# A change to a kernel

A Trainium2 kernel in raw Bass. Each change is traced through the code before it is run; then its result is given, and at the end why.

## The inputs

From the reference program:

~~~python
kernel_name = 'mk_xattn_ffn_d2_seqx_r4_875f87'
~~~

The reference program's inputs, by name, type and shape:

~~~text
x: float32 [8, 256, 256]
ctx_1024: float32 [8, 256, 256]
mask_BxSxS2_bf0: bool [8, 256, 256]
L0_xattn_Wq: float32 [256, 256]
L0_xattn_Wk: float32 [256, 256]
L0_xattn_Wv: float32 [256, 256]
L0_xattn_Wout: float32 [256, 256]
L0_xattn_b_out: float32 [256]
L0_ffn_Wg: float32 [256, 16]
L0_ffn_bg: float32 [16]
L0_ffn_bias: float32 [16]
L0_ffn_W1: float32 [16, 256, 512]
L0_ffn_b1: float32 [16, 512]
L0_ffn_W2: float32 [16, 512, 256]
L0_ffn_b2: float32 [16, 256]
L1_xattn_Wq: float32 [256, 256]
L1_xattn_bq: float32 [256]
L1_xattn_Wk: float32 [256, 256]
L1_xattn_bk: float32 [256]
L1_xattn_Wv: float32 [256, 256]
L1_xattn_bv: float32 [256]
L1_xattn_Wo: float32 [256, 256]
L1_xattn_bo: float32 [256]
L1_ffn_ln_g: float32 [256]
L1_ffn_ln_b: float32 [256]
L1_ffn_Wr: float32 [256, 7]
L1_ffn_W1: float32 [7, 256, 1024]
L1_ffn_W3: float32 [7, 256, 1024]
L1_ffn_W2: float32 [7, 1024, 256]
L1_ffn_W1s: float32 [256, 1024]
L1_ffn_W3s: float32 [256, 1024]
L1_ffn_W2s: float32 [1024, 256]
~~~

## The kernel

This version passes the check below. Parts that the changes do not touch are left out, as marked.

~~~python
from contextlib import ExitStack, contextmanager
import numpy as np
import concourse.bass as bass
from concourse import mybir
F32 = mybir.dt.float32
F32R = mybir.dt.float32r
BF16 = mybir.dt.bfloat16
I32 = mybir.dt.int32
U32 = mybir.dt.uint32
U8 = mybir.dt.uint8
ALU = mybir.AluOpType
ACT = mybir.ActivationFunctionType
AX = mybir.AxisListType
P = 128
B, S, D = 8, 256, 256
T = B * S
NT = T // P
TPB = S // P
DC = D // P
H = 16
DK = D // H
# ... lines 22 to 24 left out
STACK_Q = (0, 0, 0, 1, 1, 2)
STACK_K = (0, 1, 2, 0, 1, 0)
KS = len(STACK_Q) * DK
G = 4
KT = KS + 2 * G
NG = H // G
ROWS = P // G
MASKED = -1e30
# ... lines 33 to 58 left out
def alloc(nc, ctx):
    def sb(name, shape, dt=F32):
        return ctx.enter_context(nc.sbuf_tensor(name, shape, dt))
# ... lines 62 to 66 left out
    m["identb"] = sb("identb", [P, P], BF16)
    m["ones"] = sb("ones", [P, P], BF16)
    m["before"] = sb("before", [P, P], BF16)
    m["minus"] = sb("minus", [P, G, S], BF16)
    m["gate"] = sb("gate", [P, 2, NT])
    m["slot"] = sb("slot", [P, 2, NT], U32)
    m["slot_back"] = sb("slot_back", [P, 2, NT], U32)
    m["place"] = sb("place", [P, 2 * NT])
    m["count"] = sb("count", [P, P])
    m["lane_of"] = sb("lane_of", [P, 1])
    m["tile_of"] = sb("tile_of", [P, NT])
    m["block_expert"] = sb("block_expert", [P, NB0], I32)
    return m
LAST_ROWS = slice((B - 1) * TPB, NT)
def primed(eng, *signals):
    for s in signals:
        eng.sem_inc(s, 1)
def done(n):
    return n + 2
def before(n):
    return n + 1
def store_parts(eng, parts_dram, w, n, parts, stored):
    dst = parts_dram[w, bass.ds(n, 1)].rearrange("n a c p s -> p (n a c) s")
    eng.dma_start(dst, parts.rearrange("p a c s -> p (a c) s")).then_inc(stored, 16)
def load_stack(eng, stack, j, parts_dram, w, n, loaded, only=range(PARTS)):
    for r, part in enumerate((STACK_Q, STACK_K)[w]):
        if part not in only:
            continue
        src = parts_dram[w, bass.ds(n, 1), part].rearrange("n c (d h) s -> d (n c) (h s)", h=HPC)
        eng.dma_start(stack[r * DK:(r + 1) * DK, j].rearrange("d (c h) s -> d c (h s)", h=HPC), src).then_inc(loaded, 16)
def lead(eng, signal, n):
    eng.sem_inc(signal, n)
def free(u):
    return u + 1
def ready(u, n=0):
    return u + 1 + n
def attend_block(nc, m, a, layer, W, parts_dram, vals, fill, ctxT, x=None, masks=None, ye=None, constants=False, ahead=None, router=None):
    causal = masks is not None
    KINDS = (1, 0)
    biased = "bq" in W
    ctx = ExitStack()
    with ctx:
        def sb(name, shape, dt=F32):
            return ctx.enter_context(nc.sbuf_tensor(f"{name}_{layer}", shape, dt))
        signal = ctx.enter_context(signals(nc, m["resting"]))
        def sem(name):
            return signal(f"{name}_{layer}")
        pool_stepped, pool_splits = sem("pool_stepped"), [0]
        measured = sem("measured")
        def sems(name, n=2):
            return [sem(f"{name}{j}") for j in range(n)]
        RING = 2
        if ahead is None:
            wk, wv, wq, wo = (sb(n, [P, DC, D]) for n in ("wk", "wv", "wq", "wo"))
            bo = sb("bo", [P, D])
            cst = sb("cst", [P, 2, DC, S])
        else:
            wk, wv, wq, wo, bo, bias, bvb, cst = (ahead[n] for n in ("wk", "wv", "wq", "wo", "bo", "bias", "bvb", "cst"))
# ... lines 125 to 130 stand in the diff
        share = sb("share", [P, 2, TPB, G])
        on = sb("on", [P, 2, TPB, H, DK])
        oT = sb("oT", [P, DC, S])
        stats = sb("stats", [P, TPB, 6])
        mv = sb("mv", [P, TPB, 2])
        row_stats = sb("row_stats", [P, NT + 2 * TPB, 6])
        mean_var = sb("mean_var", [P, NT + 2 * TPB, 2])
        spread = sb("spread", [P, NT])
        bits = sb("bits", [P, NT])
        near = sb("near", [P, NT])
        rstd = sb("rstd", [P, NT])
        offset = sb("offset", [P, NT])
        warm = sb("warm", [P, 1])
        h = sb("h", [P, 2, TPB, D])
        hT = sb("hT", [P, 2, DC, S])
        full = sb("full", [P, 2, len(KINDS), DC, S])
        rest = sb("rest", [P, len(KINDS), DC, S])
        parts = sb("cut", [P, 2, len(KINDS), PARTS, DC, S], BF16)
        if ye is not None:
            back = sb("back", [P, B, TPB, 2, D])
# ... lines 151 to 156 stand in the diff
        ps = ctx.enter_context(nc.psum_tensor(f"att_ps_{layer}", [P, 8, 512], F32))
        SB, TB, OB, MB, XB = 0, 2, 4, 6, 7
        wo_loaded, bo_loaded, bo_joined, zeros_stored = sem("wo_loaded"), sem("bo_loaded"), sem("bo_joined"), sem("zeros_stored")
        wq_loaded, wk_loaded, wv_loaded = sem("wq_loaded"), sem("wk_loaded"), sem("wv_loaded")
        v_cleared, piece_ready, pieces_stored = sem("v_cleared"), sem("piece_ready"), sems("pieces_stored", PARTS)
        x_loaded, ctx_loaded, flags_loaded = sems("x_loaded", 3), sems("ctx_loaded"), sems("flags_loaded")
        back_loaded = sems("back_loaded")
        shut_ready, later_ready, keys_set = sem("shut_ready"), sem("later_ready"), sem("keys_set")
        spread_ready, root_ready = sem("spread_ready"), sem("root_ready")
        var_ready, root_made = sem("var_ready"), sem("root_made")
        ident_ready, minus_ready, identb_ready = sem("ident_ready"), sem("minus_ready"), sem("identb_ready")
        h_ready, h_turned, hT_ready = sem("h_ready"), sem("h_turned"), sem("hT_ready")
        made = [sem("q_made"), sem("k_made")]
        taken = [sem("q_taken"), sem("k_taken")]
        v_made, v_taken = sem("v_made"), sem("v_taken")
        parts_ready = [sem("q_parts_ready"), sem("k_parts_ready")]
        parts_stored, stacks_loaded = sems("parts_stored"), sems("stacks_loaded")
        v_ready = sem("v_ready")
        scored, reduced = sem("scored"), sem("reduced")
        top_ready, top_turned, row_ready = sem("top_ready"), sem("top_turned"), sem("row_ready")
        scoredT, exped, valued, o_ready = sem("scoredT"), sem("exped"), sem("valued"), sem("o_ready")
        o_turned, normed = sem("o_turned"), sem("normed")
        all_turned, all_taken = sem("all_turned"), sem("all_taken")
        out_made, out_taken = sem("out_made"), sem("out_taken")
        block = ctx.enter_context(nc.Block())
        AHEAD = 2 * H
        FEED, NORM = 2, 3
        MAGIC = 0x5F3759DF
        SLOTS = {0: ("k", 0), 1: ("k", 1), 3: ("rows", 0), 5: ("all", 0), 7: ("q", 0), 8: ("q", 1),
                 10: ("out", 0), 11: ("out", 1), 13: ("v", 0), 14: ("v", 1)}
        TAKEN = {2: "k", 4: "rows", 6: "all", 9: "q", 15: "v"}
        H_SLOTS = (0, 1)
        UNITS = [(0, 0, 4), (1, 0, 2), (1, 2, 2)] if causal else [(t, x, 2) for t in range(TPB) for x in (0, 2)]
        NU = len(UNITS)
        WIDE = S + P if causal else 2 * S
        def keys(qt):
            return (qt + 1) * P if causal else S
        def first_q(kt):
            return kt * P if causal else 0
        def after(at):
            n, j, r, g = at
            return (n, j, r, g + 1) if g + 1 < NG else (n + 1, 1 - j, r + j, 0)
        def prior(at):
            n, j, r, g = at
            return (n, j, r, g - 1) if g else (n - 1, 1 - j, None, NG - 1)
        def group(at):
            return at[0] * NG + at[3]
        def unit_bank(at, u):
            return SB + (at[3] * NU + u) % RING
        def fed(n):
            return not isinstance(n, int) or n + FEED < B
        def normed_ahead(n):
            return not isinstance(n, int) or n + NORM < B
        def batches(eng, batch):
            batch(0, 0, 0, True, False)
            with eng.Fori(0, (B - NORM - 1) // 2) as i:
                batch(2 * i + 1, 1, i, False, False)
                batch(2 * i + 2, 0, i + 1, False, False)
            for n in range(B - NORM, B):
                batch(n, n % 2, n // 2, False, n == B - 1)
        def by_query(at):
            return ps[:, OB + at[3] % 2, S:2 * S].rearrange("p (t x r) -> p t x r", t=TPB, x=G)
        def early(f):
            return isinstance(f, int) and f < FEED
# ... lines 221 to 227 stand in the diff
            return fed(n)
        def xres_tile(n, t):
            return m["xres"][:, bass.ds(n * TPB + t, 1), :].rearrange("p a d -> p (a d)")
        def split(eng, f, w):
            j, at = f % 2, KINDS.index(w)
            whole, r, pt = full[:, j, at], rest[:, at], parts[:, j, at]
            eng.wait_ge(taken[w], f + 1)
            if f >= 2:
                eng.wait_ge(parts_stored[j], 16 * len(KINDS) * (f // 2))
            first = eng.tensor_copy(pt[:, 0], whole)
            eng.drain()
            eng.tensor_tensor(r, whole, pt[:, 0], ALU.subtract)
            eng.drain()
            second = eng.tensor_copy(pt[:, 1], r)
            eng.drain()
            third = eng.tensor_tensor(pt[:, 2], r, pt[:, 1], ALU.subtract)
            if f == 0 and w == 0:
                first.then_inc(piece_ready, 1)
                second.then_inc(piece_ready, 1)
            third.then_inc(parts_ready[w], 1)
        def split_stepwise(pool, f, w):
            j, at = f % 2, KINDS.index(w)
            whole, r, pt = full[:, j, at], rest[:, at], parts[:, j, at]
            step = 3 * (pool_splits[0] + 1)
            pool_splits[0] += 1
            pool.wait_ge(taken[w], f + 1)
            if f >= 2:
                pool.wait_ge(parts_stored[j], 16 * len(KINDS) * (f // 2))
            pool.tensor_copy(pt[:, 0], whole).then_inc(pool_stepped, 1)
            pool.wait_ge(pool_stepped, step - 2)
            pool.tensor_tensor(r, whole, pt[:, 0], ALU.subtract).then_inc(pool_stepped, 1)
            pool.wait_ge(pool_stepped, step - 1)
            pool.tensor_copy(pt[:, 1], r).then_inc(pool_stepped, 1)
            pool.wait_ge(pool_stepped, step)
            pool.tensor_tensor(pt[:, 2], r, pt[:, 1], ALU.subtract).then_inc(parts_ready[w], 1)
        def masks_of(f):
            return flags[:].rearrange("p w (b k) -> p w b k", b=B)[:, :, f].rearrange("p w (t k) -> p w t k", t=TPB)
        def close(eng, f):
            eng.wait_ge(flags_loaded[f >= FEED], 16 * 2)
            eng.tensor_scalar(shut[:, :, f], masks_of(f), MASKED, None, ALU.mult)
            eng.drain()
            eng.tensor_tensor(shut[:, :, f], shut[:, :, f], later[:], ALU.add).then_inc(shut_ready, 1)
        def rows_back(eng, f):
            for loaded in back_loaded:
                eng.wait_ge(loaded, 16 * TPB * (f + 1))
        def stats_at(f, ring, t):
            return NT + ring[0] * TPB + t if ring else f * TPB + t
        def root(eng, f, n):
            def of(ap, lo=f * TPB):
                return ap[:, lo:lo + n * TPB]
            at = stats_at(f, (f % 2,) if ye is not None and f >= NORM else None, 0)
            y, off, a = of(rstd), of(offset), of(near)
            newton(eng, y, of(mean_var[:, :, 1], at), of(spread), of(bits), a)
            eng.tensor_tensor(a, of(mean_var[:, :, 0], at), y, ALU.mult)
            eng.drain()
            return eng.tensor_scalar(off, a, -1.0, None, ALU.mult)
        def newton(eng, y, var, nh, b, a):
            eng.tensor_scalar(nh, var, LN_EPS, None, ALU.add)
# ... lines 286 to 289 left out
            eng.tensor_scalar(y.bitcast(I32), b, -0.5, float(MAGIC), ALU.mult, ALU.add)
            for _ in range(3):
# ... lines 292 to 296 left out
                eng.tensor_scalar(a, a, 1.5, None, ALU.add)
# ... lines 298 to 301 left out
        def _(sp):
# ... lines 303 to 315 left out
            if x is not None:
# ... lines 317 to 322 left out
                if causal:
# ... lines 324 to 336 left out
            def first_queries():
# ... lines 338 to 341 left out
                for part in range(PARTS):
                    sp.wait_ge(pieces_stored[part], 16)
                    load_stack(sp, qs, 0, parts_dram, 0, 0, stacks_loaded[0], (part,))
# ... lines 345 to 356 left out
            if causal:
# ... lines 358 to 372 left out
        def _(pool):
# ... lines 374 to 385 left out
            def values(n):
# ... lines 387 to 389 left out
                for t in range(TPB):
                    to = v[:, n % 2, t, :, 0:DK]
                    if biased:
                        last = pool.tensor_tensor(to, vals[:, n * TPB + t], bvb[:].rearrange("p (h d) -> p h d", h=H), ALU.add)
# ... lines 394 to 396 left out
            def join_bias(f):
                pool.wait_ge(h_ready, f + 1)
                xt = m["xres"][:, f * TPB:(f + 1) * TPB]
                pool.tensor_tensor(xt, xt, bo[:].unsqueeze(1).to_broadcast([P, TPB, D]), ALU.add).then_inc(bo_joined, 1)
# ... lines 401 to 403 left out
            if constants:
# ... lines 405 to 409 left out
                for part in range(2):
                    pool.drain()
                    last = pool.affine_select(out=m["minus"][:], in_=m["minus"][:], compare_op=ALU.not_equal, fill=-1.0,
                                              base=-(KS + part * G), pattern=[[-1, G], [0, S]], channel_multiplier=1)
                last.then_inc(minus_ready, 1)
                pool.tensor_copy(m["identb"][:], m["ident"][:]).then_inc(identb_ready, 1)
            if causal:
                pool.memset(later[:], 0.0)
                pool.drain()
                for t in range(TPB):
                    pool.affine_select(out=later[:, 0, t], in_=later[:, 0, t], compare_op=ALU.is_ge, fill=MASKED,
                                       base=t * P, pattern=[[-1, S]], channel_multiplier=1)
                    last = pool.affine_select(out=later[:, 1, t], in_=later[:, 1, t], compare_op=ALU.is_ge, fill=MASKED,
# ... lines 423 to 439 left out
                gather(NORM)
            if causal:
                pool.wait_ge(shut_ready, 1)
                close(pool, 1)
            if ahead is None:
                pool.wait_ge(bo_loaded, 16)
            join_bias(0)
            join_bias(1)
            if ye is not None:
                split_stepwise(pool, 1, 0)
            if fill:
                pool.memset(zeros[:], 0.0)
                pool.drain()
            for n in range(B):
                f = n + FEED
                coming = n + NORM + 1
                if ye is not None and coming < B:
                    gather(coming, (0,))
                if n + 1 < B:
                    values(n + 1)
                if ye is not None and coming < B:
                    gather(coming, (1,))
                if fed(n):
                    if ye is not None:
                        split_stepwise(pool, f, 1)
                    else:
                        split(pool, f, 1)
                    join_bias(f)
                if ye is not None and normed_ahead(n) or n == 0:
                    pool.wait_ge(spread_ready, n + 1)
                    root(pool, n + NORM, 1 if ye is not None else B - NORM).then_inc(root_ready, 1)
                if fed(n):
                    split(pool, f, 0)
                    if causal:
                        close(pool, f)
                clear_rows(n)
            pool.wait_ge(measured, 1)
            known = slice(0, LAST_ROWS.start)
            newton(pool, m["rstd"][:, known], m["mv"][:, known, 1], spread[:, known], bits[:, known], near[:, known])
            if fill:
                pool.wait_ge(zeros_stored, 16 * len(fill) * B)
        @block.vector
        def _(dve):
            lead(dve, reduced, RING)
            lead(dve, normed, 2)
            lead(dve, out_taken, 1)
            def combine(f, t, c):
                xt = xres_tile(f, t)
                dve.scalar_tensor_tensor(out=xt, in0=back[:, bass.ds(f, 1), t, c, :].rearrange("p a d -> p (a d)"),
                                         scalar=m["gate"][:, c, bass.ds(f * TPB + t, 1)], in1=xt, op0=ALU.mult, op1=ALU.add)
            def moments(f, t, ring=None):
                dve.bn_stats(row_stats[:, stats_at(f, ring, t), :], xres_tile(f, t))
            def averages(f, ring=None):
                for t in range(TPB):
                    last = dve.bn_aggr(mean_var[:, stats_at(f, ring, t), :], row_stats[:, stats_at(f, ring, t), :])
                return last
# ... lines 496 to 501 stand in the diff
                g = at[3]
                tp, pt = tops_at(g), top_parts[:, g % 2]
                floor = FLOOR if causal else -3e38
                dve.drain()
                dve.tensor_scalar(pt[:, :, 0], tp, floor, None, ALU.max)
                dve.drain()
                dve.scalar_tensor_tensor(out=pt[:, :, 1], in0=tp, scalar=floor, in1=pt[:, :, 0], op0=ALU.max, op1=ALU.subtract).then_inc(top_ready, 1)
            def normalize(at):
                n, j, r, g = at
                dve.wait_ge(o_turned, ready(group(at)))
                sums, dst = by_query(at)[:, :, :, DK], share[:, g % 2]
                if causal:
                    dve.tensor_scalar(dst, sums, 1e-30, None, ALU.max)
                    dve.drain()
                    dve.reciprocal(dst, dst)
                else:
                    dve.reciprocal(dst, sums)
                dve.drain()
                dve.tensor_tensor(on[:, j, :, g * G:(g + 1) * G, :], by_query(at)[:, :, :, 0:DK],
                                  dst.unsqueeze(3).to_broadcast([P, TPB, G, DK]), ALU.mult).then_inc(normed, 1)
            def residual(n):
                dve.wait_ge(bo_joined, n + 1)
                dve.wait_ge(out_made, n + 1)
                xt = m["xres"][:, bass.ds(n * TPB, TPB), :]
                dve.tensor_tensor(xt, xt, ps[:, XB, :].rearrange("p (t d) -> p t d", t=TPB), ALU.add).then_inc(out_taken, 1)
            def statistics(n, t):
                dve.bn_stats(stats[:, t, :], xres_tile(n, t))
            def aggregate(n):
                dve.drain()
                for t in range(TPB):
                    dve.bn_aggr(mv[:, t, :], stats[:, t, :])
                dve.drain()
                moved = dve.tensor_copy(m["mv"][:, bass.ds(n * TPB, TPB), :], mv[:])
                if isinstance(n, int) and n == B - 2:
                    moved.then_inc(measured, 1)
            def set_keys(j):
                for g in range(NG):
                    last = dve.tensor_copy(ks[KS:KT, j, g * G:(g + 1) * G, :], m["minus"][KS:KT])
                last.then_inc(keys_set, 1)
            def batch(n, j, r, first, last):
                f = n + NORM
                gathered = ye is not None and normed_ahead(n)
                for g in range(NG):
                    at = (n, j, r, g)
                    more, started = not (last and g == NG - 1), not (first and g == 0)
                    for u in range(NU):
                        if g == 0 and u == 0 and gathered:
                            rows_back(dve, f)
                            dve.wait_ge(root_ready, f - 1)
                        if more:
                            reduce(after(at), u)
                        if g == 0 and gathered:
                            t, c = u % TPB, u // TPB
                            if u == TPB:
                                dve.drain()
                            combine(f, t, c)
# ... lines 558 to 580 left out
                    if g == 1 and first and ye is None:
                        dve.drain()
                        for i in range(NORM, B):
                            closing = averages(i)
                        closing.then_inc(spread_ready, 1)
                    if g == 3 and not first:
                        aggregate(n - 1)
            def prepare(f, n, k):
                for i in range(f, f + n):
                    if ye is not None:
                        rows_back(dve, i)
                        for c in range(2):
                            if c:
                                dve.drain()
                            for t in range(TPB):
                                combine(i, t, c)
                        dve.drain()
                    else:
                        dve.wait_ge(x_loaded[i > 0], 16)
                    for t in range(TPB):
                        moments(i, t)
                dve.drain()
                for i in range(f, f + n):
                    averages(i)
                dve.drain()
                some = slice(f * TPB, (f + n) * TPB)
                dve.tensor_scalar(spread[:, some], mean_var[:, some, 1], LN_EPS, None, ALU.add).then_inc(var_ready, 1)
                dve.wait_ge(root_made, k)
                dve.reciprocal(rstd[:, some], rstd[:, some])
                dve.drain()
                dve.scalar_tensor_tensor(out=offset[:, some], in0=mean_var[:, some, 0], scalar=-1.0, in1=rstd[:, some],
                                         op0=ALU.mult, op1=ALU.mult).then_inc(root_ready, 1)
            if ye is not None:
                dve.memset(v[:], 1.0).then_inc(v_cleared, 1)
                set_keys(0)
                set_keys(1)
                split(dve, 0, 1)
                prepare(0, 1, 1)
                split(dve, 1, 1)
                split(dve, 0, 0)
                prepare(1, 1, 2)
                prepare(NORM - 1, 1, 3)
            else:
                prepare(0, 1, 1)
                split(dve, 0, 1)
                prepare(1, NORM - 1, 2)
                split(dve, 0, 0)
                if constants:
                    dve.wait_ge(minus_ready, 1)
                set_keys(0)
                if causal:
                    dve.wait_ge(later_ready, 1)
                    close(dve, 0)
                split(dve, 1, 1)
            for u in range(NU):
                reduce((0, 0, 0, 0), u)
# ... lines 637 to 643 stand in the diff
            for t in range(TPB):
                statistics(B - 1, t)
            aggregate(B - 1)
        @block.scalar
        def _(act):
            lead(act, exped, RING)
            def norm_rows(f, j, t):
                if t == 0:
                    if ye is not None:
                        act.wait_ge(root_ready, f + 1)
                    elif isinstance(f, int):
                        act.wait_ge(root_ready, (1, 2, 2, 3)[min(f, NORM)])
                    else:
                        act.wait_ge(root_ready, 3)
                    if not (isinstance(f, int) and f < 2):
                        act.wait_ge(h_turned, f - 1)
                i = bass.ds(f * TPB + t, 1)
                last = act.activation(h[:, j, t, :], xres_tile(f, t), ACT.Identity, scale=rstd[:, i], bias=offset[:, i])
                if t == TPB - 1:
                    last.then_inc(h_ready, 1)
            def take_turned(f, j):
                act.wait_ge(h_turned, f + 1)
                if not (isinstance(f, int) and f < 2):
                    act.wait_ge(made[0], f - 1)
                act.activation(hT[:, j].rearrange("p c s -> p (c s)"), ps[:, place(f, OB), :], ACT.Copy).then_inc(hT_ready, 1)
            def take_whole(f, j, w):
                bank, to = place(f, (TB, SB)[w]), full[:, j, KINDS.index(w)]
                act.wait_ge(made[w], f + 1)
                if not (isinstance(f, int) and f < 2):
                    act.wait_ge(parts_ready[w], f - 1)
                if biased:
                    for c in range(DC):
                        last = act.activation(to[:, c, :], ps[:, bank, c * S:(c + 1) * S], ACT.Identity, bias=bias[:, w, c:c + 1])
                else:
                    last = act.activation(to.rearrange("p c s -> p (c s)"), ps[:, bank, :], ACT.Copy)
                last.then_inc(taken[w], 1)
            def take_values(f):
                act.wait_ge(v_made, f + 1)
                act.activation(vals[:, bass.ds(f * TPB, TPB), :, :],
                               ps[:, place(f, OB), :].rearrange("p (t h d) -> p t h d", t=TPB, h=H), ACT.Copy).then_inc(v_taken, 1)
            def take(at):
                g = at[3]
                act.wait_ge(valued, ready(group(at), 2))
                act.wait_ge(normed, free(group(at)))
                act.activation(o[:, g % 2], ps[:, OB + g % 2, 0:S], ACT.Copy).then_inc(o_ready, 1)
            def take_all(n):
                act.wait_ge(all_turned, n + 1)
                act.activation(oT[:].rearrange("p c s -> p (c s)"), ps[:, XB, :], ACT.Copy).then_inc(all_taken, 1)
            def take_unit(n, j, slot):
                kind, f = TAKEN.get(slot), n + FEED
                if kind is None or not comes(n, kind):
                    return
                if kind == "k":
                    take_whole(f, j, 1)
                elif kind == "rows":
                    take_turned(f, j)
# ... lines 700 to 705 left out
            def batch(n, j, r, first, last):
                for g in range(NG):
                    at = (n, j, r, g)
                    act.wait_ge(top_turned, ready(group(at)))
                    act.activation(qs[KS:KT, j, g * G:(g + 1) * G, :], ps[KS:KT, TB, 0:S].unsqueeze(1).to_broadcast([2 * G, G, S]),
                                   ACT.Copy).then_inc(row_ready, 1)
                    if not (first and g == 0):
                        take(prior(at))
                    act.wait_ge(valued, free(group(at)))
                    for x0 in range(G):
                        slot = g * G + x0
                        take_unit(n, j, slot)
                        act.wait_ge(scoredT, ready(n * H + slot, AHEAD))
                        act.activation(probs[:, g % 2, x0, 0:WIDE], ps[:, TB + x0 % RING, 0:WIDE], ACT.Exp, scale=DK ** -0.5).then_inc(exped, 1)
                        if slot in H_SLOTS and fed(n):
                            norm_rows(n + FEED, j, H_SLOTS.index(slot))
# ... lines 722 to 731 left out
            square_root(0, 1, 1)
            for f in range(FEED):
                if ye is None and f:
                    take_whole(f, f, 1)
                for t in range(TPB):
                    norm_rows(f, f, t)
                if ye is None and f == 0:
                    take_whole(f, f, 1)
                take_turned(f, f)
                if f and ye is not None:
                    square_root(NORM - 1, 1, 3)
                    act.activation(warm[:], offset[:, 0:1], ACT.Exp)
                take_whole(f, f, 0)
                if f == 0:
                    square_root(1, 1 if ye is not None else NORM - 1, 2)
                if ye is None:
                    take_values(f)
            if ye is None:
                act.activation(warm[:], offset[:, 0:1], ACT.Exp)
            batches(act, batch)
            take((B - 1, 1, None, NG - 1))
            take_all(B - 1)
        @block.tensor
        def _(pe):
            lead(pe, valued, 2)
            lead(pe, scoredT, AHEAD)
            def turn_rows(f, j):
                pe.wait_ge(h_ready, f + 1)
                for t in range(TPB):
                    for c in range(DC):
                        last = pe.transpose(ps[:, place(f, OB), c * S + t * P:c * S + (t + 1) * P], h[:, j, t, c * P:(c + 1) * P], m["ident"][:])
                last.then_inc(h_turned, 1)
            def make_queries(f, j, dh):
                if dh == 0:
                    pe.wait_ge(hT_ready, f + 1)
                for c in range(DC):
                    last = pe.matmul(ps[:, place(f, TB), dh * S:(dh + 1) * S], wq[:, c, dh * P:(dh + 1) * P], hT[:, j, c, :],
                                     start=c == 0, stop=c == DC - 1)
                if dh == DC - 1:
                    last.then_inc(made[0], 1)
            def make_keys(f, j, r, dh):
                if dh == 0:
                    pe.wait_ge(ctx_loaded[j], 16 * (r + 1))
                for c in range(DC):
                    last = pe.matmul(ps[:, place(f, SB), dh * S:(dh + 1) * S], wk[:, c, dh * P:(dh + 1) * P], cst[:, j, c, :],
                                     start=c == 0, stop=c == DC - 1)
                if dh == DC - 1:
                    last.then_inc(made[1], 1)
            def make_values(f, j, t):
                for c in range(DC):
                    last = pe.matmul(ps[:, place(f, OB), t * D:(t + 1) * D], cst[:, j, c, t * P:(t + 1) * P], wv[:, c, :],
                                     start=c == 0, stop=c == DC - 1)
                if t == TPB - 1:
                    last.then_inc(v_made, 1)
            def score(at, u):
                n, j, r, g = at
# ... lines 788 to 802 stand in the diff
            def turn_tops(at):
                n, j, r, g = at
                pe.wait_ge(top_ready, ready(group(at)))
                pe.wait_ge(exped, free(n * H + g * G))
                for t in range(TPB):
                    last = pe.matmul(ps[KS:KT, TB, t * P:(t + 1) * P], top_parts[:, g % 2, t].rearrange("p a g -> p (a g)"),
                                     m["identb"][:], start=True, stop=True, tile_position=(0, KS))
                last.then_inc(top_turned, 1)
            def scoreT(at, x0):
                n, j, r, g = at
# ... lines 813 to 818 stand in the diff
                col = 0
                for kt in range(TPB):
                    q0 = first_q(kt)
                    out = ps[:, TB + x0 % RING, col:col + S - q0]
                    col += S - q0
                    last = pe.matmul(out, ks[:, j, hd, kt * P:(kt + 1) * P], qs[:, j, hd, q0:S], start=True, stop=not causal)
                    if causal:
                        last = pe.matmul(out, m["identb"][:], closed(n, 1, kt, q0, S), start=False, stop=True)
                last.then_inc(scoredT, 1)
            def value(at):
                n, j, r, g = at
                if g == 0:
                    pe.wait_ge(v_ready, n + 1)
                pe.wait_ge(normed, free(group(at)))
                pe.wait_ge(exped, ready(n * H + g * G + G - 1, RING))
                for kt in range(TPB):
                    q0 = first_q(kt)
                    for x0 in range(G):
                        last = pe.matmul(ps[x0 * ROWS:(x0 + 1) * ROWS, OB + g % 2, q0:S], v[:, j, kt, g * G + x0, :],
                                         probs[:, g % 2, x0, kt * S:kt * S + S - q0], start=kt == 0, stop=kt == TPB - 1,
                                         tile_position=(0, x0 * ROWS))
                last.then_inc(valued, 1)
            def turn_o(at):
                g = at[3]
                pe.wait_ge(o_ready, ready(group(at)))
                for t in range(TPB):
                    last = pe.transpose(ps[:, OB + g % 2, S + t * P:S + (t + 1) * P], o[:, g % 2, t * P:(t + 1) * P], m["ident"][:])
                last.then_inc(o_turned, 1)
            def turn_all(n, j):
                pe.wait_ge(normed, ready(n * NG + NG - 1, 2))
                for c in range(DC):
                    for t in range(TPB):
                        last = pe.transpose(ps[:, XB, c * S + t * P:c * S + (t + 1) * P],
                                            on[:, j, t].rearrange("p h d -> p (h d)")[:, c * P:(c + 1) * P], m["ident"][:])
                last.then_inc(all_turned, 1)
            def project(n, t):
                if t == 0:
                    pe.wait_ge(all_taken, n + 1)
                for c in range(DC):
                    last = pe.matmul(ps[:, XB, t * D:(t + 1) * D], oT[:, c, t * P:(t + 1) * P], wo[:, c, :], start=c == 0, stop=c == DC - 1)
                if t == TPB - 1:
                    last.then_inc(out_made, 1)
            def feed(n, j, r, slot):
                if slot not in SLOTS or not comes(n, SLOTS[slot][0]):
                    return
                kind, half = SLOTS[slot]
                f = n + FEED
                first = isinstance(n, int) and n == 0
                if kind == "k":
                    if half == 0:
                        pe.wait_ge(v_taken, f)
                    make_keys(f, j, r + 1, half)
                elif kind == "rows":
                    pe.wait_ge(taken[1], f + 1)
                    turn_rows(f, j)
                elif kind == "all":
# ... lines 875 to 894 left out
            def batch(n, j, r, first, last):
                for g in range(NG):
                    at = (n, j, r, g)
                    more, started = not (last and g == NG - 1), not (first and g == 0)
                    def score_next(u):
                        if more and u < NU:
                            score(after(at), u)
                    if first and g == NG - 1 and ahead is None:
                        pe.wait_ge(wo_loaded, 16)
                    score_next(0)
                    turn_tops(at)
                    if started:
                        value(prior(at))
                    score_next(1)
                    scoreT(at, 0)
                    feed(n, j, r, g * G)
                    if ye is not None and first and g == 0:
                        pe.wait_ge(taken[0], FEED)
                    scoreT(at, 1)
                    score_next(2)
                    feed(n, j, r, g * G + 1)
                    if started:
                        turn_o(prior(at))
                    scoreT(at, 2)
                    score_next(3)
                    feed(n, j, r, g * G + 2)
                    scoreT(at, 3)
                    feed(n, j, r, g * G + 3)
# ... lines 923 to 962 left out
            batches(pe, batch)
# ... lines 964 to 970 left out
def route_block(nc, m, layer, E, a, hall, router, shared=None, biases=None, rows=None, W=None, ctxT=None, ahead=None):
    ctx = ExitStack()
    with ctx:
        def sb(name, shape, dt=F32):
            return ctx.enter_context(nc.sbuf_tensor(f"{name}_r{layer}", shape, dt))
# ... lines 976 to 1014 left out
        ps = ctx.enter_context(nc.psum_tensor(f"route_ps_{layer}", [P, 8, 512], F32))
        TB, LB, RB, CB, WB = 0, 2, 4, 5, 6
# ... lines 1017 to 1148 left out
        def _(dve):
            dve.tensor_scalar(m["rstd"][:, LAST_ROWS], m["mv"][:, LAST_ROWS, 1], LN_EPS, None, ALU.add).then_inc(var_ready, 1)
            dve.wait_ge(w_loaded, loads)
            if not capped:
                dve.tensor_tensor(bias[:, 0], bias[:, 0], bias[:, 1], ALU.add)
                dve.drain()
            def norm(n):
# ... lines 1156 to 1163 left out
                if capped:
# ... lines 1165 to 1167 left out
                    last = dve.tensor_tensor(hall[:, n * TPB:(n + 1) * TPB], hn[:, n], lng[:, 1].unsqueeze(1).to_broadcast([P, TPB, D]), ALU.add)
# ... lines 1169 to 1171 left out
            def pick_two(q):
# ... lines 1173 to 1182 left out
                else:
                    dve.tensor_tensor(logits[:, tiles], made, over_tiles(bias[:, 0]), ALU.add).then_inc(logits_taken, 1)
                dve.drain()
                src = logits
                for c in range(2):
# ... lines 1188 to 1194 left out
                    else:
                        dve.drain()
                        then(dve.scalar_tensor_tensor(out=left[:, tiles], in0=pick[:, 0, tiles], scalar=MASKED, in1=logits[:, tiles],
                                                      op0=ALU.mult, op1=ALU.add))
# ... lines 1199 to 1214 left out
            then(dve.tensor_reduce(counted[:], pick[:, 0].rearrange("p t e -> p e t"), AX.X, ALU.add))
            dve.tensor_copy(firsts[:], counted[:]).then_inc(firsts_ready, 1)
            if capped:
                dve.tensor_tensor(work[:], over_all(rise[:]), picks, ALU.mult)
                dve.drain()
                then(dve.tensor_reduce(home[:], work[:], AX.X, ALU.add))
            else:
                dve.wait_ge(totals_made, 1)
                then(dve.tensor_reduce(load[:], ps[:, CB, 0:TQ * E].rearrange("p (t e) -> p e t", t=TQ), AX.X, ALU.add))
                then(dve.tensor_tensor(full[:], load[:].unsqueeze(2).to_broadcast([P, E, NT]), steps[:].unsqueeze(1).to_broadcast([P, E, NT]), ALU.is_gt))
                then(dve.tensor_reduce(nblk[:], full[:], AX.X, ALU.add))
                then(dve.tensor_tensor(cum[:], nblk[:].unsqueeze(1).to_broadcast([P, E, E]), upto[:], ALU.mult))
                then(dve.tensor_reduce(last_blk[:], cum[:], AX.X, ALU.add))
# ... lines 1228 to 1230 left out
            then(dve.tensor_scalar(m["gate"][:, 0], e2[:], 1.0, None, ALU.add))
# ... lines 1232 to 1235 left out
            if capped:
                then(dve.tensor_tensor(work[:], ranks, picks, ALU.mult))
                then(dve.tensor_reduce(pos[:], work[:], AX.X, ALU.add))
                then(dve.tensor_scalar(kept[:], pos[:], float(CAP), None, ALU.is_lt))
                then(dve.scalar_tensor_tensor(out=slotf[:], in0=home[:], scalar=float(CAP), in1=pos[:], op0=ALU.mult, op1=ALU.add))
# ... lines 1241 to 1244 left out
                then(dve.tensor_scalar(kept[:], kept[:], -OUT_OF_RANGE, OUT_OF_RANGE, ALU.mult, ALU.add))
                then(dve.tensor_tensor(slotf[:], slotf[:], kept[:], ALU.add))
                dve.tensor_copy(m["slot"][:].rearrange("p c t -> p (c t)"), slotf[:])
            else:
                then(dve.tensor_tensor(work[:], ranks, over_all(base[:]), ALU.add))
                then(dve.tensor_tensor(work[:], work[:], picks, ALU.mult))
                then(dve.tensor_reduce(pos[:], work[:], AX.X, ALU.add))
# ... lines 1252 to 1254 left out
                then(dve.tensor_reduce(owner[:], past[:], AX.X, ALU.add))
                then(dve.tensor_scalar(owner[:], owner[:], float(E - 1), None, ALU.min))
                dve.tensor_copy(m["block_expert"][:], owner[:])
def experts0_block(nc, m, a, rows, ye, b1, b2, b_loaded):
    ctx = ExitStack()
    with ctx:
        def sb(name, shape, dt=F32):
            return ctx.enter_context(nc.sbuf_tensor(f"{name}_e0", shape, dt))
# ... lines 1263 to 1281 left out
        ps = ctx.enter_context(nc.psum_tensor("e0_ps", [P, 8, 512], F32))
        XB, HB, YB, OB = 0, 2, 4, 6
# ... lines 1284 to 1319 left out
        def _(act):
            lead(act, hid_ready, 2)
            for k in range(0, 2 * NT, MARKS):
                some = slice(k, k + MARKS)
                act.wait_ge(blocks_marked, k // MARKS + 1)
                act.activation(tokens[:, some, 0], in_block[:, some], ACT.Identity, scale=m["lane_of"][:]).then_inc(lanes_ready, 1)
# ... lines 1326 to 1352 left out
        def _(dve):
# ... lines 1354 to 1358 left out
            dve.tensor_scalar(shifted[:], place[:], -(P - 1) / 2, 1.0 / P, ALU.add, ALU.mult)
            dve.drain()
            dve.tensor_scalar(blk[:], shifted[:], ROUNDER, None, ALU.add)
# ... lines 1362 to 1364 left out
            dve.scalar_tensor_tensor(out=lane[:], in0=blk[:], scalar=-float(P), in1=place[:], op0=ALU.mult, op1=ALU.add)
# ... lines 1366 to 1378 left out
            dve.scalar_tensor_tensor(out=owner[:], in0=ps[:, OB, NB0:2 * NB0], scalar=float(P), in1=carried[:],
                                     op0=ALU.mult, op1=ALU.add).then_inc(owners_ready, 1)
# ... lines 1381 to 1386 left out
            def take_sums(i, j):
# ... lines 1388 to 1391 left out
                dve.tensor_tensor(y[:, j], ps[:, YB + j % 2, 0:D], b2[:, bass.ds(e, 1), :].rearrange("p a d -> p (a d)"),
                                  ALU.add).then_inc(y_ready, 1)
# ... lines 1394 to 1451 left out
def experts1_block(nc, m, a, hall, xe, ye, out, sw, sw_loaded):
    ctx = ExitStack()
    with ctx:
        def sb(name, shape, dt=F32):
            return ctx.enter_context(nc.sbuf_tensor(f"{name}_e1", shape, dt))
# ... lines 1457 to 1474 left out
        ps = ctx.enter_context(nc.psum_tensor("e1_ps", [P, 8, 512], F32))
        AB, BB, YB, XB = 0, 2, 4, 7
# ... lines 1477 to 1636 left out
        def _(dve):
# ... lines 1638 to 1656 left out
            def shared_joins(lot, lo, hi):
                xt = m["xres"][:, lot.tiles[lo]:lot.tiles[lo] + hi - lo].rearrange("p n d -> p (n d)")
                return dve.tensor_tensor(xt, xt, ps[:, YB + lo // 2:YB + hi // 2].rearrange("p b f -> p (b f)"), ALU.add)
            def routed_join(tiles):
                for c in range(2):
                    for t in tiles:
                        xt = m["xres"][:, t]
                        dve.scalar_tensor_tensor(out=xt, in0=back[:, t, c], scalar=m["gate"][:, c, t:t + 1], in1=xt, op0=ALU.mult, op1=ALU.add)
# ... lines 1665 to 1805 left out
            def sb(scope, name, shape, dt=F32):
                return scope.enter_context(nc.sbuf_tensor(f"{name}_ahead", shape, dt))
# ... lines 1808 to 1859 left out
~~~

## The check

Each version is built for the chip and then run in the instruction-level simulator with its race detector on. The run must end, and the outputs must be finite and agree with the reference within bounds. A version can fail by a data race, a semaphore race, a deadlock, NaN or inf, wrong values, a read of memory that it has not written, or a refusal by the build. The simulator fills memory that was never written with NaN and refuses most reads of bytes that still belong to an earlier tile.

## Change 1, to the kernel above

~~~diff
--- before.py
+++ after.py
@@ -125,6 +125,7 @@
         qs, ks = sb("qs", [KT, 2, H, S], BF16), sb("ks", [KT, 2, H, S], BF16)
         stacks = (qs, ks)
         top_parts = sb("top_parts", [P, 2, TPB, 2, G], BF16)
+        row_tops = sb("row_tops", [P, 2, TPB, G])
         probs = sb("probs", [P, 2, G, TPB * S])
         v = sb("v", [P, 2, TPB, H, ROWS])
         o = sb("o", [P, 2, S])
@@ -151,6 +152,7 @@
         if fill:
             zeros = sb("zeros", [P, 2048])
         if causal:
+            closed_scores = sb("closed_scores", [P, TPB, G, S], BF16)
             shut = sb("shut", [P, 2, B, TPB, S], BF16)
             flags = sb("flags", [P, 2, B * TPB * S], U8)
             later = sb("later", [P, 2, TPB, S], BF16)
@@ -221,7 +223,7 @@
         def place(f, bank):
             return bank + f if early(f) else XB
         def tops_at(g):
-            return ps[:, MB, (g % 2) * TPB * G:(g % 2 + 1) * TPB * G].rearrange("p (t x) -> p t x", t=TPB)
+            return row_tops[:, g % 2]
         def comes(n, kind):
             if kind in ("all", "out"):
                 return not (isinstance(n, int) and n == 0)
@@ -496,6 +498,16 @@
             def reduce(at, u):
                 qt, x0, heads = UNITS[u]
                 dve.wait_ge(scored, ready(group(at) * NU + u))
+                if causal:
+                    if at[3] == 0 and u == 0:
+                        dve.wait_ge(shut_ready, at[0] + 1)
+                    for x1 in range(heads):
+                        col = x1 * 512 // heads
+                        last = dve.tensor_tensor_reduce(out=closed_scores[:, qt, x0 + x1, 0:keys(qt)], in0=ps[:, unit_bank(at, u), col:col + keys(qt)],
+                                                        in1=shut[:, 0, at[0], qt, 0:keys(qt)], scale=1.0, scalar=MASKED, op0=ALU.add, op1=ALU.max,
+                                                        accum_out=tops_at(at[3])[:, qt, x0 + x1:x0 + x1 + 1])
+                    last.then_inc(reduced, 1)
+                    return
                 src = ps[:, unit_bank(at, u), :].rearrange("p (h k) -> p h k", h=heads)[:, :, 0:keys(qt)]
                 dve.tensor_reduce(tops_at(at[3])[:, qt, x0:x0 + heads], src, AX.X, ALU.max).then_inc(reduced, 1)
             def tops(at):
@@ -637,7 +649,11 @@
             tops((0, 0, 0, 0))
             if ye is None:
                 split(dve, 1, 0)
-            batches(dve, batch)
+            if causal:
+                for n in range(B):
+                    batch(n, n % 2, n // 2, n == 0, n == B - 1)
+            else:
+                batches(dve, batch)
             normalize((B - 1, 1, None, NG - 1))
             residual(B - 1)
             dve.drain()
@@ -788,15 +804,11 @@
                 qt, x0, heads = UNITS[u]
                 if g == 0 and u == 0:
                     pe.wait_ge(stacks_loaded[j], 16 * len(STACK_Q) * 2 * (r + 1))
-                    if causal:
-                        pe.wait_ge(shut_ready, n + 1)
                 pe.wait_ge(reduced, free(group(at) * NU + u))
                 for x1 in range(heads):
                     hd = g * G + x0 + x1
                     out = ps[:, unit_bank(at, u), x1 * 512 // heads:x1 * 512 // heads + keys(qt)]
-                    last = pe.matmul(out, qs[0:KS, j, hd, qt * P:(qt + 1) * P], ks[0:KS, j, hd, 0:keys(qt)], start=True, stop=not causal)
-                    if causal:
-                        last = pe.matmul(out, m["identb"][:], closed(n, 0, qt, 0, keys(qt)), start=False, stop=True)
+                    last = pe.matmul(out, qs[0:KS, j, hd, qt * P:(qt + 1) * P], ks[0:KS, j, hd, 0:keys(qt)], start=True, stop=True)
                 last.then_inc(scored, 1)
             def closed(n, w, t, lo, hi):
                 return shut[:, w, bass.ds(n, 1), t, lo:hi].rearrange("p a k -> p (a k)")
@@ -813,6 +825,8 @@
                 hd = g * G + x0
                 if x0 == 0:
                     pe.wait_ge(row_ready, ready(group(at)))
+                if x0 == 0 and g == 0 and causal:
+                    pe.wait_ge(shut_ready, n + 1)
                 if x0 == 0 and g == 0:
                     pe.wait_ge(keys_set, 1 if ye is None and isinstance(n, int) and n == 0 else 2)
                 pe.wait_ge(exped, free(n * H + hd))
~~~

### Trace

1. Hunks in diff order.
- SBUF: `row_tops` [128, 2, 2, 4] F32, 64 B per partition.
- SBUF, causal only: `closed_scores` [128, 2, 4, 256] BF16, 4096 B.
- `tops_at(g)`: from PSUM bank MB=6 to `row_tops[:, g % 2]`.
- `reduce`: causal branch with a `shut_ready` wait, one `tensor_tensor_reduce` per head, one `reduced` increment.
- DVE batch loop: unrolled when causal.
- PE `score`: `shut_ready` wait and mask matmul removed, stop now True.
- PE `scoreT`: `shut_ready` wait added at g=0, x0=0.

2. `row_tops`. The writers are the causal `accum_out` and the non-causal `dve.tensor_reduce(tops_at(...)[:, qt, x0:x0 + heads], ...)`. The readers are the two instructions in `tops`. Is all of one half written before it is read? Causal units (0,0,4), (1,0,2), (1,2,2) fill qt 0 heads 0-3, qt 1 heads 0-1 and qt 1 heads 2-3: 8 columns of 8. The non-causal units are (t, 0 or 2, 2) for t=0,1, also 8 of 8. The view is [P, 2, 4], the shape of `pt[:, :, 0]`. In `tops`, `dve.drain()` stands before the first read. The Trainium skill says consecutive DVE operations do not by themselves make a read-after-write safe; this drain supplies the wait.

3. `closed_scores`. No printed line reads it. Group g and group g+1 write the same bytes, both from DVE. Can those writes meet unordered? The opening runs all three reduces and then `tops((0, 0, 0, 0))`, whose drains separate them from the next group's reduces. Within a group, (qt, x0+x1) takes eight distinct rows. The calls to `tops` inside `batch` are among the left-out lines, but the diff does not alter them, and `top_ready` has to rise once per group for `turn_tops`. The overlap closes on those drains.

4. Operands of the new instruction. `in0` is a PSUM fp32 slice, `in1` is BF16 in SBUF, `out` is BF16 in SBUF and `accum_out` is a [128,1] fp32 slice in SBUF. The Trainium skill's PSUM page allows VectorE one tensor input from PSUM, and there is exactly one. No output goes to PSUM, so the 4-byte write rule is not touched. Only one tensor input is in SBUF, so the hang between two SBUF inputs in different quadrants does not arise. The reduction is a max into fp32, not a low-precision sum.

5. Columns and banks. For unit 0, heads=4 gives `col` 0, 128, 256, 384 with keys(0)=128. For units 1 and 2, heads=2 gives `col` 0 and 256 with keys(1)=256. PE writes `x1 * 512 // heads` with the same widths, so all reads lie in one 512-column bank and are written. Both sides use `unit_bank(at, u)`. For g=0 the units take banks 0, 1, 0; for g=1 they take 1, 0, 1.

6. Does the `reduced` count still match? DVE leads by RING=2, then adds one per unit through `last.then_inc(reduced, 1)`. PE waits `free(group*3+u)`. Unit 0 needs 1 and unit 1 needs 2, both met by the lead. Unit 2 needs 3, met after unit 0 is reduced, and unit 2 reuses bank 0. The last unit is 32*3-1=95 and needs 96, which means unit 93 is done; that was its bank's earlier user. The increment sits only on the last head: does it cover the earlier heads' reads? The Trainium skill describes VectorE as a strict FIFO in which an unheld operation can start before the previous pipe is empty. The later head's instruction still reads its inputs behind the earlier head's reads, so its completion follows them. No PE write can enter the bank early.

7. Who writes `shut` before DVE reads it? `close(dve, 0)` increments `shut_ready` to 1. The first `reduce((0,0,0,0), 0)` waits for at[0]+1 = 1 on that own increment. Pool waits for 1, then `close(pool, 1)` makes 2. At batch 0, g=3, `after(at)` is (1,1,0,0) and DVE waits for 2. At batch 3, g=3, it waits for 5, which is `close(pool, 4)` from Pool iteration 2. At batch 6 it waits for 8, which is `close(pool, 7)` from iteration 5. In batch 7 the last group has `more` False, so at[0]=8 never occurs. Units 1, 2 and groups 1-3 follow the g=0, u=0 wait in DVE order. Each f has its own slice of `shut`, so nothing is overwritten later.

8. Can two increments meet one of these waits? Value 1 comes from DVE and Pool goes on only after it. Values 2 to 8 come from Pool in sequence. Inside `close`, the masking multiply and the `later` add have a drain between them. For GpSimd the Trainium skill warns that cores are not ordered across partitions, but both operations use the same partitions on the same core, and the increment is on the second operation.

9. Deadlock. Before, PE waited `shut_ready >= n+1` ahead of the score matmuls and DVE waited on `scored`, so DVE already depended on that close. Now DVE waits for it directly and PE passes earlier. Is there a new cycle through Pool? In iteration n-1 Pool closes n+1 after needing `taken` and `h_ready` of that same f, both fed by batch n-1, and `parts_stored` of f-2, which is fed earlier. Batch 0 also needs `spread_ready`, which DVE gives at g=1, before its g=3 wait for 2. The wait for 3 comes only at batch 1, g=3. No edge is new in effect, so no cycle forms.

10. The removed PE wait also guarded the transposed mask matmul, which still reads `closed(n, 1, ...)`. The new wait in `scoreT` at x0=0, g=0 for n+1 precedes every `scoreT` of batch n. In the PE loop n=2i+1 or 2i+2 forms n+1 as the removed wait did. For batch 0 it needs 1; for batch 7 it needs 8. The removed matmul also used `m["identb"]`; `turn_tops` reads it too, and no identb wait appears among the removed lines. The matmul keeps start=True and now stop=True; the Trainium skill says `last_mm` has no observable effect, and each region is one single-matmul group.

11. Values. Previously the maximum was over QK plus a mask of 0, -1e30 or -2e30; now the same sum is formed on DVE. The initial value MASKED is -1e30 and `floor` clamps afterwards with FLOOR; the value of FLOOR is left out, but its use is unchanged. -2e30 is finite in BF16 and fp32. Could a BF16 rounding of `out` reach the result? `accum_out` is fp32. Even a rounded maximum would enter only as the shift that `minus` subtracts from every key of a row, and `normalize` divides by the sum with the same shift. It cancels.

12. The unrolled DVE loop. The old calls for n=1..6 were j=1,0,1,0 with r=i or i+1, then n%2 and n//2. The new arguments are the same: n=1 gives (1,0), n=2 gives (0,1), n=4 gives (0,2). `fed(n)` and `normed_ahead(n)` for n=1..4 give 3..6 < 8 and 4..7 < 8, True as before. `measured` is incremented only when `aggregate` gets n == 6, called once from batch 7. `bass.ds` with an int is already used by `statistics(B - 1, t)`. Does `shut[:, 0, at[0], ...]` ever get a loop register? All calls now pass ints. Other engines keep their loops and only counts link them. Lines 558 to 580 of `batch` are left out.

13. Space. Growth is 4160 B in the causal block and 64 B elsewhere. Lines 62-66 and the ahead buffers are left out, so the total cannot be formed; a refusal there remains possible.

14. Weighing. No printed line shows a fault. The riskiest new access is DVE's read of `shut[:, 0, at[0], qt, ...]`, closed by `dve.wait_ge(shut_ready, at[0] + 1)`. PE's remaining mask read is closed by the wait moved into `scoreT`. What remains is unseen space and the unseen part of `batch`. The forecast is a pass.

Verdict before the run: it passes the check (chance of passing: 80 in 100).

### Result

The version passed the check. It also gave the right result on a Trainium2 chip.

## Why change 1 passed

A near version failed with a data race:

~~~text
RaceCondition: Single-core race (core 0)
WRITE(closed_scores_0) without proper synchronization with prior op WRITE(closed_scores_0) which is DVE instruction #37, but this WRITE is only synchronized with DVE instructions through #35.
[cut]
~~~

From that version to this one:

~~~diff
--- before.py
+++ after.py
@@ -153,5 +153,5 @@
             zeros = sb("zeros", [P, 2048])
         if causal:
-            closed_scores = sb("closed_scores", [P, 2, S])
+            closed_scores = sb("closed_scores", [P, TPB, G, S], BF16)
             shut = sb("shut", [P, 2, B, TPB, S], BF16)
             flags = sb("flags", [P, 2, B * TPB * S], U8)
@@ -504,5 +504,5 @@
                     for x1 in range(heads):
                         col = x1 * 512 // heads
-                        last = dve.tensor_tensor_reduce(out=closed_scores[:, x1 % 2, 0:keys(qt)], in0=ps[:, unit_bank(at, u), col:col + keys(qt)],
+                        last = dve.tensor_tensor_reduce(out=closed_scores[:, qt, x0 + x1, 0:keys(qt)], in0=ps[:, unit_bank(at, u), col:col + keys(qt)],
                                                         in1=shut[:, 0, at[0], qt, 0:keys(qt)], scale=1.0, scalar=MASKED, op0=ALU.add, op1=ALU.max,
                                                         accum_out=tops_at(at[3])[:, qt, x0 + x1:x0 + x1 + 1])
~~~

The place most likely to break is the scratch output of the new `tensor_tensor_reduce`. One group runs eight of them on DVE, and no drain is printed between them. The passing line writes `closed_scores[:, qt, x0 + x1, 0:keys(qt)]`. Units (0,0,4), (1,0,2) and (1,2,2) give rows (0,0) to (0,3) and (1,0) to (1,3): eight writes, no row twice. The next group reuses the rows. For the first group, `tops((0, 0, 0, 0))` with its two `dve.drain()` calls stands in between.

The near version wrote `closed_scores[:, x1 % 2, 0:keys(qt)]` into [P, 2, S]. In unit 0, heads x1=0 and x1=2 share row 0, and 1 and 3 share row 1. The message reports a write after the write of DVE instruction #37, with DVE synchronised only through #35. The pair is likely two such writes two heads apart, in unit 0 or across the step to the next unit; the message does not name the heads. The rule comes from the message: queue order on DVE does not order two writes to the same bytes, even when nobody reads them.

The mask operand holds through `dve.wait_ge(shut_ready, at[0] + 1)`, and PE's remaining mask read through its own wait in `scoreT`.

The trace in hindsight. The forecast was right. Step 3 decided it: eight distinct rows within a group, drains between groups. For later groups it rested on the left-out calls to `tops`; the clean run settles that for the checker.

Step 12 is false in "The old calls for n=1..6 were j=1,0,1,0": the `Fori` has (8-3-1)//2 = 2 trips and covers n=1..4. n=5, 6 and 7 were already plain ints. The conclusion stands.

The other numbers recount: banks 0,1,0 and 1,0,1, the last `reduced` need of 96, the `shut_ready` values 2, 5 and 8, and 4096+64 = 4160 bytes.

The result settles the space doubt of step 13, and step 11's unseen FLOOR causes no mismatch in the check.

To carry over. When a DVE instruction gains a scratch output that nobody reads, list the rows it writes between two drains over every unit and head; a row written twice there, with no wait between that covers the first write, is a reported race even on one engine.
